# A change to a kernel

A Trainium2 kernel in Tile for eight cores. Each change is traced through the code before it is run; then its result is given, and at the end why.

## The inputs

From the reference program:

~~~python
kernel_name = 'mk_early_fusion_d2_tok_img256_r4_f450c7'
~~~

The reference program's inputs, by name, type and shape, before any split over the cores:

~~~text
x: bfloat16 [8, 64, 128, 64]
txt: bfloat16 [8, 32, 64]
L0_tok_W: bfloat16 [64, 1152]
L0_attn_w_qkv: bfloat16 [64, 192]
L0_attn_b_qkv: bfloat16 [192]
L0_attn_w_out: bfloat16 [64, 64]
L0_attn_b_out: bfloat16 [64]
L0_ffn_gate_w: bfloat16 [64, 16]
L0_ffn_gate_b: bfloat16 [16]
L0_ffn_w1: bfloat16 [16, 64, 128]
L0_ffn_b1: bfloat16 [16, 128]
L0_ffn_w2: bfloat16 [16, 128, 64]
L0_ffn_b2: bfloat16 [16, 64]
L0_ffn_gamma: bfloat16 [64]
L0_ffn_beta: bfloat16 [64]
L1_attn_E: bfloat16 [64, 256]
L1_attn_Dx: bfloat16 [256, 64]
L1_attn_Dy: bfloat16 [256, 64]
L1_ffn_Wg: bfloat16 [8, 64]
L1_ffn_bg: bfloat16 [8]
L1_ffn_W1: bfloat16 [8, 256, 64]
L1_ffn_b1: bfloat16 [8, 256]
L1_ffn_W2: bfloat16 [8, 64, 256]
L1_ffn_b2: bfloat16 [8, 64]
~~~

## The kernel

This version passes the check below. Lines that stand in the diff are not repeated here, as marked.

~~~python
import numpy as np
import ml_dtypes
from concourse import mybir
import concourse.bass as bass
F32 = mybir.dt.float32
BF16 = mybir.dt.bfloat16
ACT = mybir.ActivationFunctionType
ALU = mybir.AluOpType
# ... lines 9 to 14 stand in the diff
def kernel(tc, ins, outs):
    nc = tc.nc
    out = outs[0]
    bfnp = ml_dtypes.bfloat16
    t = np.arange(16)[None, :]
    f = np.arange(9)[:, None]
    dft = np.concatenate([np.cos(2 * np.pi * t * f / 16) / 4, -np.sin(2 * np.pi * t * f / 16) / 4], 0)
    hi = dft.astype(bfnp).astype(np.float32)
    lo = (dft - hi)
# ... lines 24 to 33 stand in the diff
    from contextlib import ExitStack
    with ExitStack() as es:
        cp = es.enter_context(tc.tile_pool(name="const", bufs=1))
        wp = es.enter_context(tc.tile_pool(name="work", bufs=2))
        pp = es.enter_context(tc.tile_pool(name="pexp", bufs=3))
# ... lines 39 to 47 stand in the diff
        wsrc = ins["L0_tok_W"].rearrange("o (r c) -> r o c", c=64)
        nc.sync.dma_start(out=wl[0:18], in_=wsrc)
        nc.scalar.dma_start(out=wl[18:36], in_=wsrc)
        dftt = cp.tile([36, 16], BF16, name="dftt")
        nc.gpsimd.dma_start(out=dftt[:], in_=c_dft[:, :])
        X = cp.tile([128, 17, 4, 64], BF16, name="X")
        xs = x[0].rearrange("c (s tp j) v -> tp c s (j v)", tp=2, j=4)
        for q in range(2):
            for tp in range(2):
                eng = nc.sync if tp == 0 else nc.scalar
                eng.dma_start(out=X[tp * 64:(tp + 1) * 64, q * 8:(q + 1) * 8].rearrange("p s j v -> p s (j v)"), in_=xs[tp, :, q * 8:(q + 1) * 8])
        for tp in range(2):
            nc.gpsimd.dma_start(out=X[tp * 64:(tp + 1) * 64, 16], in_=x[0, :, 127:128, :].to_broadcast([64, 4, 64]))
        idf = cp.tile([128, 128], F32, name="idf")
        nc.gpsimd.dma_start(out=idf[:], in_=c_idf[:, :])
        idb = cp.tile([128, 128], BF16, name="idb")
        nc.sync.dma_start(out=idb[:], in_=c_idb[:, :])
        wqkv = cp.tile([65, 192], BF16, name="wqkv")
        nc.sync.dma_start(out=wqkv[0:64], in_=ins["L0_attn_w_qkv"][:, :])
        nc.sync.dma_start(out=wqkv[64:65], in_=ins["L0_attn_b_qkv"][None, :])
        txb = cp.tile([32, 64], BF16, name="txb")
        nc.sync.dma_start(out=txb[:], in_=ins["txt"][0])
        wo = cp.tile([65, 64], BF16, name="wo")
        nc.sync.dma_start(out=wo[0:64], in_=ins["L0_attn_w_out"][:, :])
        nc.sync.dma_start(out=wo[64:65], in_=ins["L0_attn_b_out"][None, :])
        gw0 = cp.tile([65, 16], BF16, name="gw0")
        nc.sync.dma_start(out=gw0[0:64], in_=ins["L0_ffn_gate_w"][:, :])
        nc.sync.dma_start(out=gw0[64:65], in_=ins["L0_ffn_gate_b"][None, :])
        w1a = cp.tile([65, 16, 128], BF16, name="w1a")
        nc.gpsimd.dma_start(out=w1a[0:64], in_=ins["L0_ffn_w1"].rearrange("e h f -> h e f"))
        nc.gpsimd.dma_start(out=w1a[64:65], in_=ins["L0_ffn_b1"][None, :, :])
        w2a = cp.tile([128, 16, 64], BF16, name="w2a")
        nc.gpsimd.dma_start(out=w2a[:], in_=ins["L0_ffn_w2"].rearrange("e f h -> f e h"))
        b2a = cp.tile([16, 64], BF16, name="b2a")
        nc.sync.dma_start(out=b2a[:], in_=ins["L0_ffn_b2"][:, :])
        gb = cp.tile([128, 2, 64], BF16, name="gb")
        nc.sync.dma_start(out=gb[:, 0], in_=ins["L0_ffn_gamma"][:].partition_broadcast(128))
        nc.sync.dma_start(out=gb[:, 1], in_=ins["L0_ffn_beta"][:].partition_broadcast(128))
        Er = cp.tile([64, 256], BF16, name="Er")
        nc.sync.dma_start(out=Er[:], in_=ins["L1_attn_E"][:, :])
        cen = cp.tile([64, 64], BF16, name="cen")
        nc.sync.dma_start(out=cen[:], in_=c_cen[:, :])
# ... lines 90 to 97 stand in the diff
        nc.sync.dma_start(out=gw1[64:65], in_=ins["L1_ffn_bg"][None, :])
        W1r = cp.tile([128, 16, 64], BF16, name="W1r")
        nc.gpsimd.dma_start(out=W1r[:], in_=ins["L1_ffn_W1"].rearrange("e (k p) d -> p (e k) d", p=128))
        W2r = cp.tile([64, 8, 256], BF16, name="W2r")
        nc.gpsimd.dma_start(out=W2r[:], in_=ins["L1_ffn_W2"].rearrange("e d h -> d e h"))
        w1b = cp.tile([65, 16, 128], BF16, name="w1b")
        nc.sync.dma_start(out=w1b[64:65], in_=ins["L1_ffn_b1"].rearrange("e (k p) -> (e k) p", p=128)[None, :, :])
        b2b = cp.tile([8, 64], BF16, name="b2b")
        nc.sync.dma_start(out=b2b[:], in_=ins["L1_ffn_b2"][:, :])
        epst = cp.tile([128, 4], F32, name="epst")
        nc.vector.memset(epst[:, 0:1], EPS)
        nc.vector.memset(epst[:, 1:2], EPS * EPS)
        onesb = cp.tile([128, 128], BF16, name="onesb")
        nc.vector.memset(onesb[:], 1.0)
        o64 = cp.tile([64, 1], BF16, name="o64")
# ... lines 113 to 247 stand in the diff
            nc.scalar.activation(pe_[:, :, 0:N], sc[:, :, 0:N], ACT.Exp, scale=0.125)
# ... lines 249 to 272 stand in the diff
            for it in range(nt):
                nc.tensor.matmul(p[0:P, it], lhsT=xT[:, it * P:(it + 1) * P], rhs=gw[:], start=True, stop=True, skip_group_check=True)
            lg = wp.tile([128, nt, E], F32, name="lg" + nm)
            nc.vector.tensor_copy(lg[0:P], p[0:P])
            mx = wp.tile([128, nt, 8], F32, name="mx" + nm)
# ... lines 278 to 395 stand in the diff
                for k in range(2):
                    nc.tensor.matmul(pq[0:P, it, 0:64], lhsT=yy[:, k, it * P:(it + 1) * P], rhs=ET[:, k], start=(k == 0), stop=(k == 1), skip_group_check=True)
# ... lines 398 to 435 stand in the diff
~~~

## The check

Each version is built for the chip and then run in the instruction-level simulator with its race detector on. The run must end, and the outputs must be finite and agree with the reference within bounds. A version can fail by a data race, a semaphore race, a deadlock, NaN or inf, wrong values, a read of memory that it has not written, or a refusal by the build. The simulator fills memory that was never written with NaN and refuses most reads of bytes that still belong to an earlier tile. Tile gives a tile its slot at its first write; tiles of one tag take their slots in the order in which the code first writes them, while other ready work may be reordered; a deadlock over slots is found when the kernel is built. The race detector takes semaphore waits and drains, with what follows from them, as order. Queue order serves between TensorE's matmuls and transposes, except in the row-tile case below; on another engine it does not order a compute instruction's write after an earlier compute instruction's read, whatever the distance. It also counts as data races, when nothing orders them, two engines on one PSUM bank and 32-partition quadrant, reads included; two matmuls from different row tiles of one tiling mode into one bank and quadrant; and two Pool instructions in which different Q7 cores both read or both write the same 16 partitions, the cores being counted from each operand's start partition. A wait on an engine's compute instruction covers its earlier compute instructions. Most reads of SBUF or PSUM bytes last written under another tensor's name are refused, padding included.

## Change 1, to the kernel above

~~~diff
--- before.py
+++ after.py
@@ -9,6 +9,7 @@
 EPS = 1e-5
 T = 1056
 NT = 9
+SAFE = 87.5
 def input_shard_spec():
     b8 = (("core_a", "core_b", "hbm"), None, None)
     return {"x": b8 + (None,), "txt": b8}
@@ -24,10 +25,14 @@
     dft2 = np.concatenate([hi, lo], 0)
     dft2 = dft2.reshape(36, 2, 2, 4).transpose(0, 2, 1, 3).reshape(36, 16).astype(bfnp)
     s_ = np.arange(128)[:, None]
-    tau = np.arange(T)[None, :]
+    tau = np.arange(256)[None, :]
     m0 = np.where(tau > s_, 0.97 ** (np.maximum(tau - 1 - s_, 0).astype(np.float64)), 0.0).astype(bfnp)
     c_dft = nc.inline_tensor(np.ascontiguousarray(dft2), name="c_dft")
     c_mask = nc.inline_tensor(np.ascontiguousarray(m0), name="c_mask")
+    dct = np.broadcast_to(0.97 ** np.arange(256, dtype=np.float64), (128, 256)).astype(bfnp)
+    dcs = (0.97 ** (255 - np.arange(256, dtype=np.float64))).reshape(2, 128).T.astype(np.float32)
+    c_dct = nc.inline_tensor(np.ascontiguousarray(dct), name="c_dct")
+    c_dcs = nc.inline_tensor(np.ascontiguousarray(dcs), name="c_dcs")
     c_idf = nc.inline_tensor(np.eye(128, dtype=np.float32), name="c_idf")
     c_idb = nc.inline_tensor(np.eye(128).astype(bfnp), name="c_idb")
     c_cen = nc.inline_tensor((np.eye(64) - 1.0 / 64).astype(bfnp), name="c_cen")
@@ -39,9 +44,9 @@
         ps = es.enter_context(tc.tile_pool(name="ps", bufs=2, space=bass.MemoryType.PSUM))
         dp = es.enter_context(tc.tile_pool(name="dram", bufs=1, space=bass.MemoryType.DRAM))
         def wk(shape, dt=F32):
-            return ps.tile(shape, dt, tag="wk", name="wk")
-        def acc(shape, dt=F32):
-            return ps.tile(shape, dt, tag="acc", name="acc")
+            return ps.tile(shape, dt, tag="wk", name="wk", bufs=3)
+        def scp(shape=(128, 2, 512), dt=F32):
+            return ps.tile(list(shape), dt, tag="sc", name="sc", bufs=2)
         nc.scalar.preload_act_table_set("natural_log_exp_and_others")
         x = ins["x"]
         wl = cp.tile([36, 64, 64], BF16, name="wl")
@@ -90,8 +95,12 @@
         Dr = cp.tile([128, 4, 64], BF16, name="Dr")
         nc.gpsimd.dma_start(out=Dr[:, 0:2], in_=ins["L1_attn_Dx"].rearrange("(k p) d -> p k d", p=128))
         nc.gpsimd.dma_start(out=Dr[:, 2:4], in_=ins["L1_attn_Dy"].rearrange("(k p) d -> p k d", p=128))
-        mask = cp.tile([128, T], BF16, name="mask")
-        nc.gpsimd.dma_start(out=mask[:], in_=c_mask[:, :])
+        mask = cp.tile([128, 256], BF16, name="mask")
+        nc.sync.dma_start(out=mask[:], in_=c_mask[:, :])
+        dct = cp.tile([128, 256], BF16, name="dct")
+        nc.sync.dma_start(out=dct[:], in_=c_dct[:, :])
+        dcs = cp.tile([128, 2], F32, name="dcs")
+        nc.sync.dma_start(out=dcs[:], in_=c_dcs[:, :])
         wgr = cp.tile([8, 64], BF16, name="wgr")
         nc.sync.dma_start(out=wgr[:], in_=ins["L1_ffn_Wg"][:, :])
         gw1 = cp.tile([65, 8], BF16, name="gw1")
@@ -113,135 +122,189 @@
         nc.vector.memset(o64[:], 1.0 / 64)
         epsr = cp.tile([128, 256], F32, name="epsr")
         nc.gpsimd.memset(epsr[:], 1e-12)
+        negh = cp.tile([128, NT], F32, name="negh")
+        nc.vector.memset(negh[:], -0.5)
+        ring = [cp.tile([65, 256], BF16, name="ring%d" % i) for i in range(6)]
+        for r_ in ring:
+            nc.vector.memset(r_[64:65], 1.0)
+        ring_ctr = [0]
+        def next_ring():
+            ring_ctr[0] += 1
+            return ring[ring_ctr[0] % len(ring)]
+        x1T = cp.tile([65, T], BF16, name="x1T")
+        nc.vector.memset(x1T[64:65], 1.0)
+        wqp = cp.tile([65, 2, 2, 4, 32], BF16, name="wqp")
+        nc.vector.memset(wqp[:], 0.0)
+        nc.vector.memset(wqp[64:65, 1, :, :, 8:9], 1.0)
+        for a in range(2):
+            nc.vector.tensor_copy(wqp[:, a, :, :, 0:8], wqkv[:, a * 64:(a + 1) * 64].rearrange("p (h g d) -> p h g d", h=2, g=4))
+        vA = cp.tile([128, 8, 8, 9], BF16, name="vA")
+        nc.gpsimd.memset(vA[:], 1.0)
+        vX = cp.tile([128, 2, 4, 9], BF16, name="vX")
+        nc.gpsimd.memset(vX[:], 0.0)
+        kX = cp.tile([128, 2, 128], BF16, name="kX")
+        nc.gpsimd.memset(kX[:], 0.0)
+        for g in range(4):
+            nc.gpsimd.memset(vX[32 * g:32 * g + 32, :, g, 8:9], 1.0)
+        wsq = cp.tile([65, 128], BF16, name="wsq")
+        nc.vector.tensor_tensor(wsq[:], wqkv[:, 0:128], wqkv[:, 0:128], ALU.mult)
+        pb = wk([1, 128])
+        nc.tensor.matmul(pb[:], lhsT=onesb[0:65, 0:1], rhs=wsq[:], start=True, stop=True)
+        fb = cp.tile([1, 18], F32, name="fb")
+        nc.vector.tensor_reduce(out=fb[:, 0:16], in_=pb[:].rearrange("p (h d) -> p h d", d=8), axis=mybir.AxisListType.X, op=ALU.add)
+        nc.vector.tensor_tensor(fb[:, 0:8], fb[:, 0:8], fb[:, 8:16], ALU.mult)
+        nc.vector.tensor_reduce(out=fb[:, 16:17], in_=fb[:, 0:8], axis=mybir.AxisListType.X, op=ALU.max)
+        flag = cp.tile([1, 1], mybir.dt.int32, name="flag")
+        nc.vector.tensor_scalar(flag[:], fb[:, 16:17], SAFE, None, ALU.is_gt)
         pw = wk([128, 64, 8])
         for o in range(64):
             for tp in range(2):
                 nc.tensor.matmul(pw[tp * 64:(tp + 1) * 64, o, :], lhsT=wl[:, o, :], rhs=dftt[:, tp * 8:(tp + 1) * 8], start=True, stop=True, skip_group_check=True)
         weff = cp.tile([128, 8, 64], BF16, name="weff")
         nc.vector.tensor_copy(weff[:].rearrange("p k o -> p o k"), pw[:])
-        pe = acc([128, 512])
+        pe = wk([128, 512])
         for k in range(8):
             s, jj = k // 4, k % 4
             for g in range(2):
                 nc.tensor.matmul(pe[g * 64:(g + 1) * 64, :], lhsT=weff[:, k, :], rhs=X[:, s:s + 16, jj, g * 32:(g + 1) * 32], start=(k == 0), stop=(k == 7), skip_group_check=True)
         emb = cp.tile([128, 32, 16], F32, name="emb")
-        nc.vector.tensor_copy(emb[:].rearrange("p v n -> p n v"), pe[:].rearrange("p (n v) -> p n v", n=16))
+        pev = pe[:].rearrange("p (n v) -> p n v", n=16)
+        nc.vector.tensor_copy(emb[:, 0:16].rearrange("p v n -> p n v"), pev[:, :, 0:16])
+        nc.scalar.copy(emb[:, 16:32].rearrange("p v n -> p n v"), pev[:, :, 16:32])
         h = cp.tile([128, NT, 64], F32, name="h")
         pt = wk([128, 4, 2, 64])
         for r in range(4):
             nc.tensor.transpose(pt[:, r].rearrange("p a b -> p (a b)"), emb[:, r * 8:(r + 1) * 8, :].rearrange("p v n -> p (v n)"), idf[:])
-        nc.vector.tensor_copy(h[:, 0:8].rearrange("p (g r) d -> p r g d", g=2), pt[:])
+        nc.vector.tensor_copy(h[:, 0:4], pt[:, :, 0])
+        nc.scalar.copy(h[:, 4:8], pt[:, :, 1])
         nc.vector.memset(h[:, 8], 0.0)
         nc.vector.tensor_copy(h[0:32, 8], txb[:])
         def rsq(dst, src, bias):
             P = src.shape[0]
             nc.scalar.activation(dst, src, ACT.Ln, bias=bias[0:P])
             nc.scalar.activation(dst, dst, ACT.Exp, scale=-0.5)
+        def rsq_pool(dst, src, eps):
+            P, n = src.shape[0], src.shape[1]
+            nc.gpsimd.tensor_scalar(dst, src, eps, 1.0, ALU.add, ALU.mult)
+            nc.gpsimd.tensor_tensor(dst, dst, negh[0:P, 0:n], ALU.pow)
         def stats(src, P, nt, nm):
-            st = wp.tile([128, NT, 6], F32, name="st")
+            st = wp.tile([128, NT, 6], F32, name="st" + nm)
             mv = wp.tile([128, NT, 2], F32, name="mv" + nm)
             for i in range(nt):
                 nc.vector.bn_stats(st[0:P, i], src[0:P, i])
                 nc.vector.bn_aggr(mv[0:P, i], st[0:P, i])
             return mv
-        def ln(src, P, nt, nm):
+        def ln(src, P, nt, nm, act=False, dt=BF16):
             mv = stats(src, P, nt, nm)
             r = wp.tile([128, NT], F32, name="r" + nm)
-            rsq(r[0:P, 0:nt], mv[0:P, 0:nt, 1], epst[:, 0:1])
-            o = wp.tile([128, NT, 64], BF16, name="ln" + nm)
+            if act:
+                rsq(r[0:P, 0:nt], mv[0:P, 0:nt, 1], epst[:, 0:1])
+            else:
+                rsq_pool(r[0:P, 0:nt], mv[0:P, 0:nt, 1], EPS)
+            o = wp.tile([128, NT, 64], dt, name="ln" + nm)
             for i in range(nt):
                 nc.vector.tensor_scalar(o[0:P, i], src[0:P, i], mv[0:P, i, 0:1], r[0:P, i:i + 1], ALU.subtract, ALU.mult)
             return o, mv, r
-        def to_T(src, P, nt, dst, D=64):
+        def to_T(src, P, nt, dst, D=64, eng=None):
             for i0 in range(0, nt, 4):
                 n = min(4, nt - i0)
                 p = wk([128, 1024], BF16)
                 for i in range(n):
                     nc.tensor.transpose(p[0:D, i * P:(i + 1) * P], src[0:P, i0 + i], idb[0:P, 0:P])
-                nc.vector.tensor_copy(dst[:, i0 * P:(i0 + n) * P], p[0:D, 0:n * P])
-        x1, _, _ = ln(h, 128, NT, "1")
-        x1T = cp.tile([65, T], BF16, name="x1T")
-        nc.gpsimd.memset(x1T[64:65], 1.0)
-        to_T(x1, 128, 8, x1T[0:64, 0:1024])
-        to_T(x1[:, 8:9], 32, 1, x1T[0:64, 1024:1056])
-        wqp = cp.tile([65, 2, 2, 4, 32], BF16, name="wqp")
-        nc.gpsimd.memset(wqp[:], 0.0)
-        for a in range(2):
-            nc.gpsimd.tensor_copy(wqp[:, a, :, :, 0:8], wqkv[:, a * 64:(a + 1) * 64].rearrange("p (h g d) -> p h g d", h=2, g=4))
+                (eng or nc.vector.tensor_copy)(dst[:, i0 * P:(i0 + n) * P], p[0:D, 0:n * P])
+        x1 = cp.tile([128, NT, 64], BF16, name="x1")
+        for i0, n, P in ((0, 4, 128), (4, 4, 128), (8, 1, 32)):
+            mv = stats(h[:, i0:i0 + n], P, n, "1_%d" % i0)
+            r = wp.tile([128, NT], F32, name="r1_%d" % i0)
+            rsq(r[0:P, 0:n], mv[0:P, 0:n, 1], epst[:, 0:1])
+            for i in range(n):
+                (nc.gpsimd if i % 2 else nc.vector).tensor_scalar(x1[0:P, i0 + i], h[0:P, i0 + i], mv[0:P, i, 0:1], r[0:P, i:i + 1], ALU.subtract, ALU.mult)
+            to_T(x1[:, i0:i0 + n], P, n, x1T[0:64, i0 * 128:i0 * 128 + n * P], eng=nc.scalar.copy if i0 == 4 else None)
         qT = cp.tile([128, 2, T], BF16, name="qT")
         kT = cp.tile([128, 2, T], BF16, name="kT")
-        spans = [(0, 512), (512, 512), (1024, 32)]
         for a, dst in ((1, kT), (0, qT)):
             for hf in range(2):
-                for (c0, n) in spans:
-                    p = wk([128, 512])
-                    nc.tensor.matmul(p[:, 0:n], lhsT=wqp[:, a, hf].rearrange("p g d -> p (g d)"), rhs=x1T[:, c0:c0 + n], start=True, stop=True)
-                    (nc.vector.tensor_copy if hf else nc.scalar.copy)(dst[:, hf, c0:c0 + n], p[:, 0:n])
-        vA = cp.tile([128, 8, 8, 9], BF16, name="vA")
-        nc.gpsimd.memset(vA[:], 1.0)
+                p = scp()
+                for ci in range(2):
+                    nc.tensor.matmul(p[:, ci], lhsT=wqp[:, a, hf].rearrange("p g d -> p (g d)"), rhs=x1T[:, ci * 512:(ci + 1) * 512], start=True, stop=True)
+                (nc.vector.tensor_copy if hf else nc.scalar.copy)(dst[:, hf, 0:1024], p[:].rearrange("p a b -> p (a b)"))
+        p = wk([128, 2, 2, 32])
+        for a, dst in ((1, kT), (0, qT)):
+            for hf in range(2):
+                nc.tensor.matmul(p[:, a, hf], lhsT=wqp[:, a, hf].rearrange("p g d -> p (g d)"), rhs=x1T[:, 1024:1056], start=True, stop=True, skip_group_check=True)
+        nc.vector.tensor_copy(kT[:, :, 1024:1056], p[:, 1])
+        nc.vector.tensor_copy(qT[:, :, 1024:1056], p[:, 0])
         for half in range(2):
             p = wk([128, 4, 64])
             for i in range(4):
                 m = half * 4 + i
                 nc.tensor.matmul(p[:, i], lhsT=x1T[:, m * 128:(m + 1) * 128], rhs=wqkv[:, 128:192], start=True, stop=True, skip_group_check=True)
             nc.vector.tensor_copy(vA[:, half * 4:half * 4 + 4, :, 0:8].rearrange("p m h d -> p (m h) d"), p[:].rearrange("p m (h d) -> p (m h) d", d=8))
-        vX = cp.tile([128, 2, 4, 9], BF16, name="vX")
-        nc.gpsimd.memset(vX[:], 0.0)
         xrep = cp.tile([65, 4, 32], BF16, name="xrep")
         nc.gpsimd.tensor_copy(xrep[:], x1T[:, None, 1024:1056].to_broadcast([65, 4, 32]))
         p = wk([128, 64])
         nc.tensor.matmul(p[:], lhsT=xrep[:].rearrange("p a b -> p (a b)"), rhs=wqkv[:, 128:192], start=True, stop=True)
-        kX = cp.tile([128, 2, 128], BF16, name="kX")
-        nc.gpsimd.memset(kX[:], 0.0)
         for g in range(4):
             sl = slice(32 * g, 32 * g + 32)
-            nc.gpsimd.memset(vX[sl, :, g, 8:9], 1.0)
             nc.vector.tensor_copy(vX[sl, :, g, 0:8], p[sl].rearrange("p (h g d) -> p h g d", h=2, g=4)[:, :, g])
             nc.gpsimd.tensor_copy(kX[sl, :, 32 * g:32 * g + 32], kT[sl, :, 1024:1056])
-        def wtr(dst, src, P, M, n):
-            i = 0
-            while i < n:
-                c = min(n - i, 1024 // P, 8)
-                p = wk([128, 1024], BF16)
-                for j in range(c):
-                    nc.tensor.transpose(p[0:M, j * P:(j + 1) * P], src(i + j), idb[0:P, 0:P])
-                nc.vector.tensor_copy(dst(i, c), p[0:M, 0:c * P])
-                i += c
+        fv = nc.values_load(flag[0:1, 0:1], engines=(mybir.EngineType.PE, mybir.EngineType.DVE), min_val=0, max_val=1)
+        with tc.If(fv > 0):
+            for it in range(NT):
+                P = min(128, T - it * 128)
+                cs = slice(it * 128, it * 128 + P)
+                M = wp.tile([128, 2, 128], F32, name="Mx", bufs=1)
+                nc.vector.memset(M[:], 0.0)
+                for hf in range(2):
+                    for g in range(4):
+                        sl = slice(32 * g, 32 * g + 8)
+                        p = scp()
+                        p2 = wk([128, 32])
+                        for ci in range(2):
+                            nc.tensor.matmul(p[0:P, ci], lhsT=qT[sl, hf, cs], rhs=kT[sl, hf, ci * 512:(ci + 1) * 512], start=True, stop=True)
+                        nc.tensor.matmul(p2[0:P], lhsT=qT[sl, hf, cs], rhs=kT[sl, hf, 1024:1056], start=True, stop=True)
+                        m1 = wp.tile([128, 2], F32, name="m1")
+                        nc.vector.tensor_reduce(out=m1[0:P, 0:1], in_=p[0:P], axis=mybir.AxisListType.XY, op=ALU.max)
+                        nc.vector.tensor_reduce(out=m1[0:P, 1:2], in_=p2[0:P], axis=mybir.AxisListType.X, op=ALU.max)
+                        nc.vector.tensor_scalar(M[0:P, hf, 32 * g + 8:32 * g + 9], m1[0:P, 0:1], m1[0:P, 1:2], -1.0, ALU.max, ALU.mult)
+                for hf in range(2):
+                    p2 = wk([128, 128])
+                    nc.tensor.transpose(p2[:, 0:P], M[0:P, hf], idf[0:P, 0:P])
+                    nc.vector.tensor_tensor(qT[:, hf, cs], qT[:, hf, cs], p2[:, 0:P], ALU.add)
         DT = cp.tile([64, 4, 128], BF16, name="DT")
         ET = cp.tile([128, 2, 64], BF16, name="ET")
         w2b = cp.tile([128, 16, 64], BF16, name="w2b")
         def prep_weights():
-            wtr(lambda i, c: DT[:, i:i + c].rearrange("p a b -> p (a b)"), lambda i: Dr[:, i], 128, 64, 4)
+            def wtr(dst, src, P, M, n):
+                i = 0
+                while i < n:
+                    c = min(n - i, 1024 // P, 8)
+                    p = wk([128, 1024], BF16)
+                    for j in range(c):
+                        nc.tensor.transpose(p[0:M, j * P:(j + 1) * P], src(i + j), idb[0:P, 0:P])
+                    nc.vector.tensor_copy(dst(i, c), p[0:M, 0:c * P])
+                    i += c
+                    yield
+            yield from wtr(lambda i, c: DT[:, i:i + c].rearrange("p a b -> p (a b)"), lambda i: Dr[:, i], 128, 64, 4)
             p = wk([128, 2, 64])
             for i in range(2):
                 nc.tensor.matmul(p[:, i], lhsT=Er[:, i * 128:(i + 1) * 128], rhs=cen[:], start=True, stop=True, skip_group_check=True)
             nc.vector.tensor_copy(ET[:], p[:])
-            wtr(lambda i, c: gw1[0:64, :], lambda i: wgr[:], 8, 64, 1)
-            wtr(lambda i, c: w1b[0:64, i:i + c].rearrange("p a b -> p (a b)"), lambda i: W1r[:, i], 128, 64, 16)
-            wtr(lambda i, c: w2b[:, i:i + c].rearrange("p a b -> p (a b)"), lambda i: W2r[:, i // 2, (i % 2) * 128:(i % 2 + 1) * 128], 64, 128, 16)
-        blocks = [(256 * b, 128, 2, 2 * b) for b in range(4)]
-        txt_blk = (1024, 32, 1, 8)
-        def attention(blk):
-            t0, P, nt, m0_ = blk
+            yield
+            yield from wtr(lambda i, c: gw1[0:64, :], lambda i: wgr[:], 8, 64, 1)
+            yield from wtr(lambda i, c: w1b[0:64, i:i + c].rearrange("p a b -> p (a b)"), lambda i: W1r[:, i], 128, 64, 16)
+            yield from wtr(lambda i, c: w2b[:, i:i + c].rearrange("p a b -> p (a b)"), lambda i: W2r[:, i // 2, (i % 2) * 128:(i % 2 + 1) * 128], 64, 128, 16)
+        blocks = [(256 * b, 128, 2, 2 * b) for b in range(4)] + [(1024, 32, 1, 8)]
+        TXT = 4
+        def attention(bi):
+            t0, P, nt, m0_ = blocks[bi]
             N = P * nt
-            O = acc([128, nt, 8, 9])
+            O = ps.tile([128, nt, 8, 9], F32, tag="O", name="O", bufs=1)
             first = [True]
             def av(o, l, r, last=False):
                 nc.tensor.matmul(o, lhsT=l, rhs=r, start=first[0], stop=last, skip_group_check=True)
                 first[0] = False
-            def step(groups, items, last):
-                sc = ps.tile([128, 2, 512], F32, tag="sc", name="sc")
-                n = len(items) * N
-                for ii, (hf, jt) in enumerate(items):
-                    for gi, g in enumerate(groups):
-                        nc.tensor.matmul(sc[:, gi, ii * N:(ii + 1) * N], lhsT=kT[32 * g:32 * g + 8, hf, jt * 128:(jt + 1) * 128], rhs=qT[32 * g:32 * g + 8, hf, t0:t0 + N], start=True, stop=True, skip_group_check=True)
-                pe_ = pp.tile([128, 2, 512], BF16, name="pe_")
-                nc.scalar.activation(pe_[:, :, 0:n], sc[:, :, 0:n], ACT.Exp, scale=0.125)
-                for ii, (hf, jt) in enumerate(items):
-                    for gi, g in enumerate(groups):
-                        for it in range(nt):
-                            av(O[0:P, it, hf * 4 + g, :], pe_[:, gi, ii * N + it * P:ii * N + (it + 1) * P], vA[:, jt, hf * 4 + g, :])
-            sc = ps.tile([128, 2, 512], F32, tag="sc", name="sc")
+            sc = scp()
             for hf in range(2):
                 nc.tensor.matmul(sc[:, hf, 0:N], lhsT=kX[:, hf, :], rhs=qT[:, hf, t0:t0 + N], start=True, stop=True, skip_group_check=True)
             pe_ = pp.tile([128, 2, 512], BF16, name="pe_")
@@ -249,24 +312,39 @@
             for hf in range(2):
                 for it in range(nt):
                     av(O[0:P, it, hf * 4:hf * 4 + 4, :], pe_[:, hf, it * P:(it + 1) * P], vX[:, hf])
-            per = 512 // N
+            yield
+            per = min(512 // N, 16)
             allitems = [(hf, jt) for hf in range(2) for jt in range(8)]
             for gp in range(2):
-                for i0 in range(0, 16, min(per, 16)):
-                    step((2 * gp, 2 * gp + 1), allitems[i0:i0 + per], False)
+                groups = (2 * gp, 2 * gp + 1)
+                for i0 in range(0, 16, per):
+                    items = allitems[i0:i0 + per]
+                    sc = scp()
+                    n = len(items) * N
+                    for ii, (hf, jt) in enumerate(items):
+                        for gi, g in enumerate(groups):
+                            nc.tensor.matmul(sc[:, gi, ii * N:(ii + 1) * N], lhsT=kT[32 * g:32 * g + 9, hf, jt * 128:(jt + 1) * 128], rhs=qT[32 * g:32 * g + 9, hf, t0:t0 + N], start=True, stop=True, skip_group_check=True)
+                    pe_ = pp.tile([128, 2, 512], BF16, name="pe_")
+                    nc.scalar.activation(pe_[:, :, 0:n], sc[:, :, 0:n], ACT.Exp, scale=0.125)
+                    for ii, (hf, jt) in enumerate(items):
+                        for gi, g in enumerate(groups):
+                            for it in range(nt):
+                                av(O[0:P, it, hf * 4 + g, :], pe_[:, gi, ii * N + it * P:ii * N + (it + 1) * P], vA[:, jt, hf * 4 + g, :])
+                    yield
             rec = wp.tile([128, nt * 8], F32, name="rec")
             Of = O[:].rearrange("p n h d -> p (n h) d")
             nc.vector.reciprocal(rec[0:P], Of[0:P, :, 8])
             ao = wp.tile([128, nt, 64], BF16, name="ao")
             nc.vector.tensor_tensor(ao[0:P].rearrange("p n (h d) -> p (n h) d", d=8), Of[0:P, :, 0:8], rec[0:P, :, None].to_broadcast([P, nt * 8, 8]), ALU.mult)
-            aoT = wp.tile([65, 256], BF16, name="aoT")
-            nc.gpsimd.memset(aoT[64:65], 1.0)
+            aoT = next_ring()
             to_T(ao, P, nt, aoT[0:64, 0:N])
             p = wk([128, nt, 64])
             for it in range(nt):
                 nc.tensor.matmul(p[0:P, it], lhsT=aoT[:, it * P:(it + 1) * P], rhs=wo[:], start=True, stop=True, skip_group_check=True)
             hb = h[0:P, m0_:m0_ + nt]
             nc.vector.tensor_tensor(hb, hb, p[0:P], ALU.add)
+            yield
+        scr_ctr = [0]
         def gate(xT, P, nt, gw, E, nm):
             N = P * nt
             p = wk([128, nt, E])
@@ -278,118 +356,181 @@
             for it in range(nt):
                 nc.vector.max(mx[0:P, it], lg[0:P, it])
             d = wp.tile([128, nt, E], F32, name="d" + nm)
-            msk = wp.tile([128, nt, E], F32, name="msk" + nm)
             nc.vector.tensor_tensor(d[0:P], lg[0:P], mx[0:P, :, 0:1].to_broadcast([P, nt, E]), ALU.subtract)
-            nc.vector.tensor_tensor(msk[0:P], lg[0:P], mx[0:P, :, 1:2].to_broadcast([P, nt, E]), ALU.is_ge)
             nc.scalar.activation(d[0:P], d[0:P], ACT.Exp)
-            nc.vector.tensor_tensor(d[0:P], d[0:P], msk[0:P], ALU.mult)
-            sm = wp.tile([128, nt], F32, name="sm" + nm)
-            nc.vector.tensor_reduce(out=sm[0:P], in_=d[0:P], axis=mybir.AxisListType.X, op=ALU.add)
-            nc.vector.reciprocal(sm[0:P], sm[0:P])
             c = wp.tile([128, nt, E], BF16, name="c" + nm)
-            nc.vector.tensor_tensor(c[0:P], d[0:P], sm[0:P, :, None].to_broadcast([P, nt, E]), ALU.mult)
+            for it in range(nt):
+                nc.vector.scalar_tensor_tensor(c[0:P, it], lg[0:P, it], mx[0:P, it, 1:2], d[0:P, it], ALU.is_ge, ALU.mult)
             cT = wp.tile([E, 256], BF16, name="cT" + nm)
             to_T(c, P, nt, cT[:, 0:N], D=E)
-            scr = dp.tile([E, N], BF16, name="scr%s%d" % (nm, scr_ctr[0]))
-            scr_ctr[0] += 1
-            nc.sync.dma_start(out=scr[:, :], in_=cT[:, 0:N])
-            cb = wp.tile([128, E, 256], BF16, name="cb" + nm)
-            nc.sync.dma_start(out=cb[:, :, 0:N], in_=scr[:, :].partition_broadcast(128))
-            return cT, cb
-        scr_ctr = [0]
-        def ffn(xT, P, nt, cT, cb, w1, w2, b2, kpe, nm):
+            rs = wp.tile([128, nt], F32, name="rs" + nm)
+            nc.vector.tensor_reduce(out=rs[0:P], in_=c[0:P], axis=mybir.AxisListType.X, op=ALU.add)
+            nc.vector.reciprocal(rs[0:P], rs[0:P])
+            return cT, rs
+        def ffn(xT, P, nt, gw, w1, w2, b2, kpe, nm, tail):
             N = P * nt
-            A = acc([128, nt, 64])
-            for it in range(nt):
-                nc.tensor.matmul(A[0:P, it], lhsT=cT[:, it * P:(it + 1) * P], rhs=b2[:], start=(it == 0), stop=False, skip_group_check=True)
+            E = 16 // kpe
+            cT, rs = gate(xT, P, nt, gw, E, nm)
+            yield
+            hs = wp.tile([128, 16, 256], BF16, name="hs", bufs=3)
+            if not tail:
+                scr = dp.tile([E, N], BF16, name="scr%s%d" % (nm, scr_ctr[0]))
+                scr_ctr[0] += 1
+                nc.sync.dma_start(out=scr[:, :], in_=cT[:, 0:N])
+                cb = wp.tile([128, E, 256], BF16, name="cb" + nm, bufs=2)
+                nc.sync.dma_start(out=cb[:, :, 0:N], in_=scr[:, :].partition_broadcast(128))
+                yield
+            cbp = None
             for i0 in range(0, 16, 2):
                 p = wk([128, 2, 256])
                 for j in range(2):
                     nc.tensor.matmul(p[:, j, 0:N], lhsT=w1[:, i0 + j], rhs=xT[:, 0:N], start=True, stop=True, skip_group_check=True)
-                hs = wp.tile([128, 2, 256], BF16, name="hs" + nm)
-                cbv = cb[:, i0:i0 + 2, 0:N] if kpe == 1 else cb[:, i0 // 2:i0 // 2 + 1, 0:N].to_broadcast([128, 2, N])
-                nc.vector.scalar_tensor_tensor(hs[:, :, 0:N], p[:, :, 0:N], 0.0, cbv, ALU.max, ALU.mult)
-                for j in range(2):
-                    for it in range(nt):
-                        nc.tensor.matmul(A[0:P, it], lhsT=hs[:, j, it * P:(it + 1) * P], rhs=w2[:, i0 + j], start=False, stop=(i0 == 14 and j == 1), skip_group_check=True)
-            return A
-        def stage_ffn0(blk):
-            t0, P, nt, m0_ = blk
+                if tail:
+                    hr = wp.tile([128, 2, 256], BF16, name="hr", bufs=4)
+                    nc.scalar.activation(hr[:, :, 0:N], p[:, :, 0:N], ACT.Relu)
+                    if kpe == 1 or i0 % 4 == 0:
+                        cbp = wk([128, 2, 256])
+                        for j in range(2):
+                            e = i0 // kpe + j
+                            nc.tensor.matmul(cbp[:, j, 0:N], lhsT=idb[0:E, e:e + 1].to_broadcast([E, 128]), rhs=cT[:, 0:N], start=True, stop=True, skip_group_check=True)
+                    cbv = cbp[:, :, 0:N] if kpe == 1 else cbp[:, (i0 // 2) % 2:(i0 // 2) % 2 + 1, 0:N].to_broadcast([128, 2, N])
+                    nc.vector.tensor_tensor(hs[:, i0:i0 + 2, 0:N], hr[:, :, 0:N], cbv, ALU.mult)
+                else:
+                    cbv = cb[:, i0:i0 + 2, 0:N] if kpe == 1 else cb[:, i0 // 2:i0 // 2 + 1, 0:N].to_broadcast([128, 2, N])
+                    if i0 % 8 == 6:
+                        hr = wp.tile([128, 2, 256], BF16, name="hr", bufs=4)
+                        nc.scalar.activation(hr[:, :, 0:N], p[:, :, 0:N], ACT.Relu)
+                        nc.gpsimd.tensor_tensor(hs[:, i0:i0 + 2, 0:N], hr[:, :, 0:N], cbv, ALU.mult)
+                    else:
+                        nc.vector.scalar_tensor_tensor(hs[:, i0:i0 + 2, 0:N], p[:, :, 0:N], 0.0, cbv, ALU.max, ALU.mult)
+                yield
+            A = wk([128, nt, 64])
+            for it in range(nt):
+                nc.tensor.matmul(A[0:P, it], lhsT=cT[:, it * P:(it + 1) * P], rhs=b2[:], start=(it == 0), stop=False, skip_group_check=True)
+            for i in range(16):
+                for it in range(nt):
+                    nc.tensor.matmul(A[0:P, it], lhsT=hs[:, i, it * P:(it + 1) * P], rhs=w2[:, i], start=False, stop=(i == 15), skip_group_check=True)
+            return A, rs
+        def stage_ffn0(bi, tail):
+            t0, P, nt, m0_ = blocks[bi]
             N = P * nt
             hb = h[:, m0_:m0_ + nt]
-            x2, _, _ = ln(hb, P, nt, "2")
-            x2T = wp.tile([65, 256], BF16, name="x2T")
-            nc.gpsimd.memset(x2T[64:65], 1.0)
+            x2, _, _ = ln(hb, P, nt, "2", act=tail)
+            nc.gpsimd.tensor_tensor(hb[0:P], hb[0:P], gb[0:P, 1:2].to_broadcast([P, nt, 64]), ALU.add)
+            x2T = next_ring()
             to_T(x2, P, nt, x2T[0:64, 0:N])
-            cT, cb = gate(x2T, P, nt, gw0, 16, "a")
-            A = ffn(x2T, P, nt, cT, cb, w1a, w2a, b2a, 1, "a")
+            yield
+            A, rs = yield from ffn(x2T, P, nt, gw0, w1a, w2a, b2a, 1, "a", tail)
             y = wp.tile([128, nt, 64], F32, name="y")
-            nc.vector.tensor_tensor(y[0:P], A[0:P], x2[0:P, 0:nt], ALU.add)
-            yn, _, _ = ln(y, P, nt, "y")
-            yg = wp.tile([128, nt, 64], F32, name="yg")
-            nc.gpsimd.tensor_tensor(yg[0:P], yn[0:P, 0:nt], gb[0:P, 0:1].to_broadcast([P, nt, 64]), ALU.mult)
-            nc.gpsimd.tensor_tensor(yg[0:P], yg[0:P], gb[0:P, 1:2].to_broadcast([P, nt, 64]), ALU.add)
-            nc.gpsimd.tensor_tensor(hb[0:P], hb[0:P], yg[0:P], ALU.add)
+            for it in range(nt):
+                nc.vector.scalar_tensor_tensor(y[0:P, it], A[0:P, it], rs[0:P, it:it + 1], x2[0:P, it], ALU.mult, ALU.add)
+            yield
+            yn, _, _ = ln(y, P, nt, "y", act=tail, dt=F32)
+            nc.vector.tensor_tensor(yn[0:P, 0:nt], yn[0:P, 0:nt], gb[0:P, 0:1].to_broadcast([P, nt, 64]), ALU.mult)
+            nc.vector.tensor_tensor(hb[0:P], hb[0:P], yn[0:P, 0:nt], ALU.add)
+            yield
         xT = cp.tile([128, 2, T], BF16, name="xT")
-        lnv = cp.tile([128, NT, 64], BF16, name="lnv")
         R = cp.tile([128, T + 1], F32, name="R")
         nc.vector.memset(R[:, 0:1], 0.0)
-        def stage_l1(blk):
-            t0, P, nt, m0_ = blk
+        Sf = cp.tile([128, 2, 64], F32, name="Sf")
+        l1_next = [0]
+        def stage_l1(bi, tail):
+            t0, P, nt, m0_ = blocks[bi]
             N = P * nt
             hb = h[:, m0_:m0_ + nt]
-            v, mv, r = ln(hb, P, nt, "v")
-            r2 = wp.tile([128, NT], F32, name="r2")
-            nc.vector.tensor_tensor(r2[0:P, 0:nt], r[0:P, 0:nt], r[0:P, 0:nt], ALU.mult)
-            nc.vector.tensor_tensor(r2[0:P, 0:nt], r2[0:P, 0:nt], mv[0:P, 0:nt, 1], ALU.mult)
-            rsq(r2[0:P, 0:nt], r2[0:P, 0:nt], epst[:, 0:1])
-            for it in range(nt):
-                nc.gpsimd.tensor_scalar(lnv[0:P, m0_ + it], v[0:P, it], r2[0:P, it:it + 1], None, ALU.mult)
+            while l1_next[0] < bi - 1:
+                yield
+            v, mv, r = ln(hb, P, nt, "v", act=tail)
             vT = wp.tile([64, 256], BF16, name="vT")
             to_T(v, P, nt, vT[:, 0:N])
+            r2 = wp.tile([128, NT], F32, name="r2")
+            nc.gpsimd.tensor_tensor(r2[0:P, 0:nt], r[0:P, 0:nt], r[0:P, 0:nt], ALU.mult)
+            nc.gpsimd.tensor_tensor(r2[0:P, 0:nt], r2[0:P, 0:nt], mv[0:P, 0:nt, 1], ALU.mult)
+            rsq_pool(r2[0:P, 0:nt], r2[0:P, 0:nt], EPS)
+            lnv = wp.tile([128, nt, 64], BF16, name="lvv")
+            lnd = wp.tile([128, nt, 64], BF16, name="lnd")
+            for it in range(nt):
+                nc.gpsimd.tensor_scalar(lnv[0:P, it], v[0:P, it], r2[0:P, it:it + 1], 1.0, ALU.mult, ALU.mult)
+                if bi != TXT:
+                    nc.gpsimd.tensor_scalar(lnd[0:P, it], v[0:P, it], r2[0:P, it:it + 1], dcs[0:P, it:it + 1], ALU.mult, ALU.mult)
+            yield
             pu = wk([128, 2, 256])
             for k in range(2):
                 nc.tensor.matmul(pu[:, k, 0:N], lhsT=DT[:, k], rhs=vT[:, 0:N], start=True, stop=True, skip_group_check=True)
             u = wp.tile([128, 2, 256], BF16, name="u")
             nc.scalar.activation(u[:, :, 0:N], pu[:, :, 0:N], ACT.Relu)
+            yield
             pU = wk([128, 256])
             for k in range(2):
                 nc.tensor.matmul(pU[:, 0:N], lhsT=onesb[:], rhs=u[:, k, 0:N], start=(k == 0), stop=(k == 1))
+            while l1_next[0] != bi:
+                yield
             nc.vector.tensor_tensor_scan(R[:, t0 + 1:t0 + 1 + N], pU[:, 0:N], epsr[:, 0:N], R[:, t0:t0 + 1], ALU.max, ALU.min)
             d = wp.tile([128, 256], F32, name="dd")
             nc.vector.scalar_tensor_tensor(d[:, 0:N], R[:, t0:t0 + N], 0.97e12, pU[:, 0:N], ALU.mult, ALU.add)
             nc.vector.tensor_scalar(d[:, 0:N], d[:, 0:N], 1e-12, None, ALU.max)
+            yield
             nc.scalar.activation(d[:, 0:N], d[:, 0:N], ACT.Ln)
             bb = wp.tile([128, 256], F32, name="bb")
             nc.scalar.activation(bb[:, 0:N], d[:, 0:N], ACT.Exp, scale=-1.0)
             a = wp.tile([128, 256], F32, name="aa")
-            nc.gpsimd.tensor_scalar(a[:, 0:N], bb[:, 0:N], 0.97, None, ALU.mult)
+            nc.gpsimd.tensor_scalar(a[:, 0:N], bb[:, 0:N], 0.97, 1.0, ALU.mult, ALU.mult)
             bu = wp.tile([128, 2, 256], F32, name="bu")
             nc.vector.tensor_tensor(bu[:, :, 0:N], u[:, :, 0:N], bb[:, None, 0:N].to_broadcast([128, 2, N]), ALU.mult)
             for k in range(2):
                 init = 0.0 if t0 == 0 else xT[:, k, t0 - 1:t0]
                 nc.vector.tensor_tensor_scan(xT[:, k, t0:t0 + N], a[:, 0:N], bu[:, k, 0:N], init, ALU.mult, ALU.add)
-            As = acc([64, 256])
-            tiles = list(range(m0_ + nt))
-            for s in tiles:
-                s0 = s * 128
-                Ps = min(128, T - s0)
-                off = max(0, s0 - t0)
+            xd = wp.tile([128, 2, 256], BF16, name="xd")
+            if bi:
+                nc.gpsimd.tensor_tensor(xd[:, :, 0:N], xT[:, :, t0:t0 + N], dct[:, None, 0:N].to_broadcast([128, 2, N]), ALU.mult)
+                Sb = wp.tile([128, 2, 64], BF16, name="Sb")
+                nc.gpsimd.tensor_copy(Sb[:], Sf[:])
+            yield
+            Pms = []
+            for s in range(nt):
+                off = s * 128
                 G = wk([128, 256])
                 for k in range(2):
-                    nc.tensor.matmul(G[0:Ps, off:N], lhsT=xT[:, k, s0:s0 + Ps], rhs=xT[:, k, t0 + off:t0 + N], start=(k == 0), stop=(k == 1))
-                Pm = wp.tile([128, 256], BF16, name="Pm")
-                nc.vector.tensor_tensor(Pm[0:Ps, off:N], G[0:Ps, off:N], mask[0:Ps, t0 + off - s0:t0 - s0 + N], ALU.mult)
-                nc.tensor.matmul(As[:, off:N], lhsT=lnv[0:Ps, s], rhs=Pm[0:Ps, off:N], start=(s == 0), stop=(s == tiles[-1]), skip_group_check=True)
+                    nc.tensor.matmul(G[0:P, off:N], lhsT=xT[:, k, t0 + off:t0 + off + P], rhs=xT[:, k, t0 + off:t0 + N], start=(k == 0), stop=(k == 1))
+                Pm = wp.tile([128, 256], BF16, name="Pm%d" % s)
+                nc.vector.tensor_tensor(Pm[0:P, off:N], G[0:P, off:N], mask[0:P, 0:N - off], ALU.mult)
+                Pms.append(Pm)
+            if bi < 3 or bi == 3:
+                xk = wk([128, nt, 2, 128], BF16)
+                for it in range(nt):
+                    for k in range(2):
+                        nc.tensor.transpose(xk[:, it, k], xT[:, k, t0 + it * 128:t0 + (it + 1) * 128], idb[:])
+                xs_ = wp.tile([128, nt, 2, 128], BF16, name="xs_")
+                nc.scalar.copy(xs_[:], xk[:])
+                yield
+                dS = wk([128, 2, 64])
+                for k in range(2):
+                    for it in range(nt):
+                        nc.tensor.matmul(dS[:, k], lhsT=xs_[:, it, k], rhs=lnd[:, it], start=(it == 0), stop=(it == nt - 1), skip_group_check=True)
+                if bi == 0:
+                    nc.vector.tensor_copy(Sf[:], dS[:])
+                else:
+                    nc.vector.scalar_tensor_tensor(Sf[:], Sf[:], float(0.97 ** 256), dS[:], ALU.mult, ALU.add)
+            l1_next[0] += 1
+            yield
+            As = wk([64, 256])
+            if bi:
+                for k in range(2):
+                    nc.tensor.matmul(As[:, 0:N], lhsT=Sb[:, k], rhs=xd[:, k, 0:N], start=(k == 0), stop=False, skip_group_check=True)
+            for s in range(nt):
+                off = s * 128
+                nc.tensor.matmul(As[:, off:N], lhsT=lnv[0:P, s], rhs=Pms[s][0:P, off:N], start=(s == 0 and bi == 0), stop=(s == nt - 1), skip_group_check=True)
             aT = wp.tile([64, 256], BF16, name="aT")
             sq = wp.tile([64, 256], BF16, name="sq")
             nc.vector.tensor_copy(aT[:, 0:N], As[:, 0:N])
             nc.scalar.activation(sq[:, 0:N], As[:, 0:N], ACT.Square)
+            yield
             py = wk([128, 2, 256])
             for k in range(2):
                 nc.tensor.matmul(py[:, k, 0:N], lhsT=DT[:, 2 + k], rhs=aT[:, 0:N], start=True, stop=True, skip_group_check=True)
             yy = wp.tile([128, 2, 256], BF16, name="yy")
             nc.vector.scalar_tensor_tensor(yy[:, :, 0:N], py[:, :, 0:N], 0.0, xT[:, :, t0:t0 + N], ALU.max, ALU.mult)
+            yield
             pq = wk([128, nt, 66])
             for it in range(nt):
                 nc.tensor.matmul(pq[0:P, it, 64:65], lhsT=sq[:, it * P:(it + 1) * P], rhs=o64[:], start=True, stop=True, skip_group_check=True)
@@ -398,38 +539,52 @@
             mw = stats(pq[:, :, 0:64], P, nt, "w")
             rw = wp.tile([128, NT], F32, name="rw")
             nc.vector.scalar_tensor_tensor(rw[0:P, 0:nt], pq[0:P, :, 64], EPS, mw[0:P, 0:nt, 1], ALU.mult, ALU.add)
-            rsq(rw[0:P, 0:nt], rw[0:P, 0:nt], epst[:, 1:2])
+            if tail:
+                rsq(rw[0:P, 0:nt], rw[0:P, 0:nt], epst[:, 1:2])
+            else:
+                rsq_pool(rw[0:P, 0:nt], rw[0:P, 0:nt], EPS * EPS)
             for it in range(nt):
                 nc.vector.scalar_tensor_tensor(hb[0:P, it], pq[0:P, it, 0:64], rw[0:P, it:it + 1], hb[0:P, it], ALU.mult, ALU.add)
-        obs = {}
-        def stage_ffn1(blk):
-            t0, P, nt, m0_ = blk
+            yield
+        def stage_ffn1(bi, tail):
+            t0, P, nt, m0_ = blocks[bi]
             N = P * nt
             hb = h[:, m0_:m0_ + nt]
-            x3, _, _ = ln(hb, P, nt, "3")
-            x3T = wp.tile([65, 256], BF16, name="x3T")
-            nc.gpsimd.memset(x3T[64:65], 1.0)
+            x3, _, _ = ln(hb, P, nt, "3", act=tail)
+            x3T = next_ring()
             to_T(x3, P, nt, x3T[0:64, 0:N])
-            cT, cb = gate(x3T, P, nt, gw1, 8, "b")
-            A = ffn(x3T, P, nt, cT, cb, w1b, w2b, b2b, 2, "b")
+            yield
+            A, rs = yield from ffn(x3T, P, nt, gw1, w1b, w2b, b2b, 2, "b", tail)
             ob = cp.tile([P, nt, 64], BF16, name="ob%d" % m0_)
-            nc.vector.tensor_tensor(ob[:], A[0:P], hb[0:P], ALU.add)
-            return ob
-        evs = {b[3]: cp.tile([b[1], 8, b[2], 64], BF16, name="ev%d" % b[3]) for b in blocks + [txt_blk]}
-        with tc.collective(replica_groups=[list(range(8))], shared_outs=[e[:] for e in evs.values()], sems=5) as cc:
-            attention(txt_blk)
-            prep_weights()
-            stage_ffn0(txt_blk)
-            order = blocks + [txt_blk]
-            for bi, blk in enumerate(order):
-                if bi < 4:
-                    attention(blk)
-                    stage_ffn0(blk)
-                stage_l1(blk)
-                ob = stage_ffn1(blk)
-                t0, P, nt, m0_ = blk
-                ev = evs[m0_]
-                cc.remote_dma_broadcast_einops(ev[:], ob[:], remote_sem=cc.sems[bi], repeat="R p n d -> S p R n d")
-                cc.wait_inc(cc.sems[bi], 16, acquire=[ev[:]])
-                for it in range(nt):
-                    nc.sync.dma_start(out=out[:, t0 + it * P:t0 + (it + 1) * P, :].rearrange("r p d -> p r d"), in_=ev[:, :, it])
+            for it in range(nt):
+                nc.vector.scalar_tensor_tensor(ob[:, it], A[0:P, it], rs[0:P, it:it + 1], hb[0:P, it], ALU.mult, ALU.add)
+            yield
+            ev = evs[bi]
+            cc.remote_dma_broadcast_einops(ev[:], ob[:], remote_sem=cc.sems[bi], repeat="R p n d -> S p R n d")
+            cc.wait_inc(cc.sems[bi], 16, acquire=[ev[:]])
+            for it in range(nt):
+                nc.sync.dma_start(out=out[:, t0 + it * P:t0 + (it + 1) * P, :].rearrange("r p d -> p r d"), in_=ev[:, :, it])
+        def rest(bi):
+            yield from stage_ffn0(bi, bi >= 3 and bi != TXT)
+            yield from stage_l1(bi, bi >= 3)
+            yield from stage_ffn1(bi, bi >= 2)
+        evs = [cp.tile([b[1], 8, b[2], 64], BF16, name="ev%d" % i) for i, b in enumerate(blocks)]
+        with tc.collective(replica_groups=[list(range(8))], shared_outs=[e[:] for e in evs], sems=5) as cc:
+            def run(g):
+                for _ in g:
+                    pass
+            pwg = prep_weights()
+            active = []
+            for bi in (0, 1, TXT, 2, 3):
+                g = attention(bi)
+                for _ in g:
+                    next(pwg, None)
+                    for c in list(active):
+                        if next(c, "end") == "end":
+                            active.remove(c)
+                active.append(rest(bi))
+            run(pwg)
+            while active:
+                for c in list(active):
+                    if next(c, "end") == "end":
+                        active.remove(c)
~~~

### Trace

1. Hunks in order.
- `SAFE`; `c_mask` narrows to 256 columns; `c_dct` and `c_dcs` are added.
- PSUM: `wk` gets bufs=3, `acc` goes, `sc` gets bufs=2; later `O` has bufs=1.
- `mask`, `dct` and `dcs` loads.
- Setup: `negh`, six `ring` tiles, `wqp`, `vA`, `vX`, `kX`, `flag`; split evacuations; `rsq_pool`; `x1` in three parts; a `tc.If` that writes row 8 of each `qT` group; `prep_weights` and `attention` become generators.
- Attention: 9 contraction rows per group.
- Gate, ffn: normalisation moves to `rs`; a tail form broadcasts through `cbp`; `hs` has bufs=3.
- `stage_l1`: carried state `Sf` and a turn counter `l1_next`.
- The driver interleaves the chains.

2. PSUM: `sc` [128,2,512] fp32 is 2 banks, times 2 = 4. `wk` is at most 2 KiB, times 3 = 3. `O` is at most 2*8*9*4 = 576 bytes, 1 bank. The sum is 8, exactly full. SBUF growth is mainly `hs` (3*8 KiB); printed tiles stay below 208 KiB.

3. Attention algebra. `wqp[64:65, 1, :, :, 8:9]` is 1 and the row 64 of `x1T` is 1, so row 8 of each `kT` group is 1 and row 8 of `qT` is 0. `kT[32 * g:32 * g + 9` adds nothing if the If is skipped, and adds -max if it is taken. `kX` copies row 8 in its own diagonal block, so text keys agree. Overflow: 0.125*65*sqrt(87.5) is about 76, and exp(76) fits fp32 and bf16. All If-body instructions are on PE or DVE, the engines given the loaded value.

4. Are all bytes written before their reads? `x1` for text uses P=32 only, and `to_T(x1[:, i0:i0 + n], P, ...)` reads those 32. `xd` and `Sb` are written and read only `if bi`. `lnd` is never touched for TXT. `Pm1` is written from column 128 and read from `off`. `mask[0:P, 0:N - off]` spans at most 256. The ring rows have 1.0 at partition 64. `fb` columns 0 to 16 are written before use. Each closes.

5. State recurrence. The weight is 0.97^(t-1-s). `dcs[p,it]` is 0.97^(255-128it-p), so the sum in `dS` decays to the block's end; `0.97 ** 256` carries it; `dct` gives 0.97^i on the read. For i=0 and s=t0-1 the weight is 1, as the mask would give. `Sb` is copied after `while l1_next[0] != bi` and before that chain's own update, so it holds earlier blocks only.

6. Driver rounds, for lifetimes across yields. A full attention has 1+16+1 = 18 rounds, TXT 4. `prep_weights` yields 7 times and ends within attention(0). Rounds: attention 1 is 1-18, TXT 19-22, block 2 is 23-40, block 3 is 41-58, drain from 59.
- c0: ffn0 1-13, l1 14-22, ffn1 23-34.
- c1: ffn0 19-31, l1 32-40, ffn1 41-52.
- c4: ffn0 23-35, then it is held by `l1_next[0] < bi - 1`.
- c2: ffn0 41-53, l1 54-62, ffn1 63-73; it sets `l1_next` to 3 in round 59.
- c3: ffn0 tail 59-70, l1 71-79 (sets 4 in round 76), ffn1 80-90.
- c4: l1 starts in 60, `pU` is written in 62 and read only in 77; ffn1 starts in 83.

7. Does `wk` deadlock? c4 holds `pU` over rounds 62-77. c2 in its ffn1 tail holds `cbp` after every even trip (rounds 65, 67, 69, 71). Two slots are held at worst, since c3's ffn0 has kpe=1 and its `cbp` does not cross a yield. In the third slot c3 writes `p`; Relu into `hr` frees it; `cbp` then takes it. c3 can thus go on to the scan that `pU` needs. In 82-93 c3 and c4 both hold one `cbp` at most, leaving one. No cycle is found here. `A`, `As`, `dS`, `G` and `pq` are all consumed before a yield.

8. Work tiles with two buffers. `ln2`, `cTa`, `rsa`: c1 19-30 and c4 23-34 overlap, two. `hs`: c0 25-34, c1 21-30 and c4 25-34, three against bufs=3. `lvv`: c2 54-60, c4 60-80, c3 71-77, two at a time. `u`: c4 61-78 and c3 72-74, two. The tag "r2" is shared by `ln(..., "2")` and `stage_l1`, but both uses are within one segment. `c` with nm "b" is "cb", while the broadcasts are "cba" and "cbb". Closed.

9. Ring reuse: a tile is overwritten on the sixth later call. c1's x2T is call 4 (round 19, last read 29) and call 10 falls in round 41. c0's x3T is call 6, last read 33; call 12 is round 59. c4's x2T is call 7, and call 13 is round 63. c2's x2T is call 10, later calls stop at 15. No live tile is overwritten.

10. Operands and ordering. The Pool gets only SBUF operands; `pq` goes through DVE. `tensor_tensor(hs..., hr, cbv)` has one PSUM input. `idb[0:E, e:e + 1].to_broadcast([E, 128])` picks row e of `cT`; for kpe=2, trip i0=2 takes index 1, expert 1. ACT and DVE both read `pe`, `pt` and `As` in one bank; Tile serialises same-bank pairs of two engines within one tile, which the Trainium skill's PSUM page demands. `sc[:, gi]` gives each row tile its own bank.

11. Pool cores: `memset(vX[:], 0.0)` and, for g = 1 to 3, `memset(vX[32 * g:32 * g + 32, ...])` write the same partitions from different cores. The GPSIMD page says program order does not order them; these overlap in one tile, so the dependency is tracked and Tile owns its semaphore. `ALU.pow` on Pool: the Trainium skill does not say whether it is allowed; nothing printed refuses it.

12. PSUM groups. `As` for bi>0 starts once over 0:N, then accumulates. In `dS`, k=1's start clears the bits after k=0 has finished; the PSUM page says data stays. `A` starts on it=0; it=1 finds clear bits and overwrites. Gate: unnormalised `c` scales both `b2` and experts, and `rs` divides afterwards.

13. Weighing: no fault follows. The riskiest new access is `pU` kept over fifteen rounds with three `wk` slots, closed by `kpe == 1` for c3's ffn0 and by `while l1_next[0] < bi - 1`, which allows only one waiting `pU`. Residual risk is a slot cycle or a refusal of the Pool power. The forecast is a pass.

Verdict before the run: it passes the check (chance of passing: 77 in 100).

### Result

The version passed the check.

## Why change 1 passed

A near version deadlocked:

~~~text
concourse.bass_interp.DeadlockException: Deadlock detected!
Tile lnv_3437 (needed by I-3439, InstTensorScalarPtr from kernel.py::451) is waiting for a slot of tag 'lnv' (without tag= or offset=, a tile's tag is its name) of pool 'work' (bufs=2); all of that tag's slots are held by lnv_2850, lnv_3424.
If the tiles on a line above must be live at the same time, raise bufs= for their tag or give some of them another tag.
Core 0, ins I-3568, InstMatmult from kernel.py::520 deadlocked waiting for instruction I-3439, InstTensorScalarPtr from kernel.py::451 to complete in instruction I-3568
[cut]
~~~

From that version to this one (the hunks that bear on the fault; 4 others are left out):

~~~diff
--- before.py
+++ after.py
@@ -439,4 +439,6 @@
             N = P * nt
             hb = h[:, m0_:m0_ + nt]
+            while l1_next[0] < bi - 1:
+                yield
             v, mv, r = ln(hb, P, nt, "v", act=tail)
             vT = wp.tile([64, 256], BF16, name="vT")
@@ -446,5 +448,5 @@
             nc.gpsimd.tensor_tensor(r2[0:P, 0:nt], r2[0:P, 0:nt], mv[0:P, 0:nt, 1], ALU.mult)
             rsq_pool(r2[0:P, 0:nt], r2[0:P, 0:nt], EPS)
-            lnv = wp.tile([128, nt, 64], BF16, name="lnv")
+            lnv = wp.tile([128, nt, 64], BF16, name="lvv")
             lnd = wp.tile([128, nt, 64], BF16, name="lnd")
             for it in range(nt):
~~~

The easiest place to break is the long wait of the text chain in `stage_l1`. Its `lnv` is written in the first segment and read only by the `As` matmuls, after `while l1_next[0] != bi`, so it outlives block 3's whole turn.

In the near version that tile was named "lnv". `ln(hb, P, nt, "v", ...)` names its own output `name="ln" + nm`, also "lnv". One tag with two slots then served both the short-lived `v` and the long-lived copy. The message shows it: `lnv_3437` waits while `lnv_2850` and `lnv_3424` hold both slots. Likely `lnv_2850` is the text chain's waiting copy and `lnv_3424` is the `v` from which block 2's `lnv_3437` is to be computed. `v` cannot be freed before that write, and the text copy cannot be freed before later turns.

`name="lvv"` separates the two. Its later holders, counted in driver rounds after attention 0, are block 2 in 54-60, text in 60-80 and block 3 in 71-77: never more than two.

The added `while l1_next[0] < bi - 1` shortens the text chain's hold but would not suffice alone: block 3 would still need `v`, its copy and the text copy in two slots (not run). The deciding rule, one tag shares its slots and a tag defaults to the name, is in the message.

The trace in hindsight. The forecast was right. Step 8 comes closest: "`lvv`: c2 54-60, c4 60-80, c3 71-77, two at a time" recounts correctly. It tested the "r2" and "cb" names for collisions but never "ln" + "v", so the point of the new name went unnoticed. Step 13 put the main risk on `pU`.

One false detail in step 8: "`hs`: c0 25-34, c1 21-30 and c4 25-34". The first writes come one round later, 26, 22 and 26, since round 25 or 21 ends at the `cb` yield; three live tiles remains right.

The pass settles, for the build and simulator, the open slot cycle of step 7 and the Pool `ALU.pow` of step 11, which rested on nothing printed; the chip is not settled.

To carry over. When chains are interleaved and a tile moves into a shared pool, list every name that helpers build by concatenation, and count per tag all tiles live together, including those held by a chain waiting for its turn.
